# A change to a kernel

A Trainium2 kernel in Tile for eight cores. Each change is traced through the code before it is run; then its result is given, and at the end why.

## The inputs

From the reference program:

~~~python
kernel_name = 'mk_vit_tower_d1_tok_img1024_r4_2ecd1b'
~~~

The reference program's inputs, by name, type and shape, before any split over the cores:

~~~text
x: bfloat16 [32, 96, 96, 3]
L0_tok_W_proj: bfloat16 [256, 768]
L0_tok_b_proj: bfloat16 [256]
L0_tok_pos_emb: bfloat16 [36, 256]
L0_attn_Wq: bfloat16 [256, 256]
L0_attn_Wk: bfloat16 [256, 256]
L0_attn_Wv: bfloat16 [256, 256]
L0_attn_Wo: bfloat16 [256, 256]
L0_ffn_gate_w: bfloat16 [8, 256]
L0_ffn_w1: bfloat16 [8, 256, 704]
L0_ffn_w2: bfloat16 [8, 704, 256]
L0_ffn_w3: bfloat16 [8, 256, 704]
L0_ffn_sw1: bfloat16 [256, 384]
L0_ffn_sw2: bfloat16 [384, 256]
L0_ffn_sw3: bfloat16 [256, 384]
~~~

## The kernel

This version passes the check below.

~~~python
import numpy as np
import ml_dtypes
import concourse.bass as bass
import concourse.tile as tile
from concourse import mybir
from contextlib import ExitStack
from concourse.libnrt import PhysicalAddress, get_dma_mask_from_physical, logical_to_physical_core_id
ACT = mybir.ActivationFunctionType
ALU = mybir.AluOpType
AX = mybir.AxisListType
BF = mybir.dt.bfloat16
F32 = mybir.dt.float32
ALL = ("core_a", "core_b", "hbm")
_WB = dict(SEL=144, MASK=64, MASKE=64, TRI=72, ONE=72, IOTA=256, PAR=3, C256=1, PAD=1)
C = {}
_o = 0
for _k, _v in _WB.items():
    C[_k] = (_o, _o + _v)
    _o += _v
CB_END = _o
def input_shard_spec():
    return {"x": (ALL, None, None, None)}
def _consts():
    c = np.zeros((128, CB_END), np.float32)
    def blk(n):
        return c[:, C[n][0]:C[n][1]]
    p = np.arange(128)
    for n in range(36):
        blk("SEL")[n] = (np.arange(144) % 36 == n)
    blk("SEL")[36] = 1.0
    n = p % 64
    blk("MASK")[:, 0:36] = (n[:, None] <= np.arange(36)[None, :]) & (n[:, None] < 36)
    m = blk("MASKE")
    m[:] = blk("MASK")
    e0 = np.float32(ml_dtypes.bfloat16(2e-6))
    m[n == 36] = e0
    m[n == 37] = 2e-6 - e0
    k = np.arange(72)
    blk("TRI")[:72] = (k[:, None] < k[None, :]) - 256.0 * np.eye(72)
    blk("ONE")[:72] = 1.0
    blk("IOTA")[:] = np.repeat(np.arange(64), 4)[None, :] - 256.0
    blk("PAR")[:, 0] = np.where((p // 16) % 2 == 0, 0.0, -30000.0)
    blk("PAR")[:, 1] = np.where((p // 16) % 2 == 1, 0.0, -30000.0)
    blk("PAR")[:, 2] = np.where(n < 36, 0.0, -30000.0)
    blk("C256")[:] = 1.0 / 256
    return c.astype(ml_dtypes.bfloat16)
def kernel(tc, ins, outs):
    nc = tc.nc
    V, S, P, T = nc.vector, nc.scalar, nc.gpsimd, nc.tensor
    out = outs[0]
    cb_ = _consts()
    cdB = nc.inline_tensor(cb_, name="kconstb")
    with (
        tc.sbuf_pool(name="wts", bufs=1) as wp,
        tc.sbuf_pool(name="act", bufs=1) as sp,
        tc.sbuf_pool(name="rot", bufs=6) as rp,
        tc.psum_pool(name="hps", bufs=1) as hp,
        tc.psum_pool(name="ps", bufs=5) as pp,
    ):
        es = ExitStack()
        es2 = ExitStack()
        es3 = ExitStack()
        es2.enter_context(tc.manual_schedule())
        tp = es.enter_context(tc.psum_pool(name="tps", bufs=1))
        def ps(dt=F32):
            return pp.tile([128, 512 if dt == F32 else 1024], dt, tag="ps", name="ps")
        zer = sp.tile([128, 512], BF, name="zer")
        idt = sp.tile([128, 128], BF, name="idt")
        c256 = sp.tile([128, 1], BF, name="c256")
        c256n = sp.tile([128, 1], BF, name="c256n")
        c256m = sp.tile([128, 128], BF, name="c256m")
        eps5 = sp.tile([128, 1], F32, name="eps5")
        eps = sp.tile([128, 1], F32, name="eps")
        dmy = sp.tile([128, 1], F32, name="dmy")
        cc = sp.tile([128, 2, 256], BF, name="cc")
        V.memset(idt[:], 1.0)
        V.memset(zer[:], 0.0)
        V.memset(eps[:], 1.0)
        V.memset(c256[:], 1.0 / 256)
        V.memset(eps5[:], 1e-5)
        V.memset(c256n[:], -1.0 / 256)
        V.memset(c256m[:], 1.0 / 256)
        every = [sp.tile([72, 8, 256], BF, name=f"every{g}") for g in range(2)]
        xpr = sp.tile([128, 2, 4, 64], BF, name="xpr")
        yr = [sp.tile([128, 256], BF, name=f"yr{i}") for i in range(2)]
        wpn = sp.tile([128, 2, 768], BF, name="wpn")
        wpr = ins["L0_tok_W_proj"].rearrange("(t p) k -> p t k", p=128)
        for hf in range(2):
            nc.sync.dma_start(out=wpn[:, :, hf * 384:(hf + 1) * 384], in_=wpr[:, :, hf * 384:(hf + 1) * 384])
        P.affine_select(out=idt[:], in_=idt[:], compare_op=ALU.is_equal, fill=0.0, base=0, pattern=[[-1, 128]], channel_multiplier=1)
        xt = sp.tile([72, 2, 768], BF, name="xt")
        xr = ins["x"].rearrange("b (h p) (w q) c -> w (b h) p (q c)", p=16, q=16)
        for w in range(6):
            (nc.sync if w < 3 else P).dma_start(
                out=xt[(w % 3) * 24:(w % 3) * 24 + 24, w // 3, :].rearrange("a (p q) -> a p q", p=16), in_=xr[w])
        S.preload_act_table_set("natural_log_exp_and_others")
        wn = {}
        for n in "kqvo":
            wn[n] = sp.tile([128, 2, 256], BF, name=f"wn{n}")
        cst = sp.tile([128, CB_END], BF, name="cst")
        ld = lambda n: nc.sync.dma_start(out=wn[n][:], in_=ins[f"L0_attn_W{n}"].rearrange("(t p) k -> p t k", p=128))
        ld("k")
        ld("q")
        nc.sync.dma_start(out=cst[:], in_=cdB[:, :])
        ld("v")
        ld("o")
        gn = sp.tile([8, 256], BF, name="gn")
        half = (nc.sync.partition_id() % 2) * 4
        nc.sync.dma_start(out=gn[0:4, :], in_=ins["L0_ffn_gate_w"][bass.ds(half, 4), :])
        nc.sync.dma_start(out=gn[4:8, :], in_=ins["L0_ffn_gate_w"][bass.ds(4 - half, 4), :])
        pos = sp.tile([37, 256], BF, name="pos")
        P.dma_start(out=pos[0:36, :], in_=ins["L0_tok_pos_emb"][:, :])
        P.dma_start(out=pos[36:37, :], in_=ins["L0_tok_b_proj"].rearrange("(a d) -> a d", a=1))
        sw1 = wp.tile([128, 2, 384], BF, name="sw1")
        sw3 = wp.tile([128, 2, 384], BF, name="sw3")
        sw2 = wp.tile([128, 3, 256], BF, name="sw2")
        nc.sync.dma_start(out=sw1[:], in_=ins["L0_ffn_sw1"].rearrange("(t p) k -> p t k", p=128))
        nc.sync.dma_start(out=sw3[:], in_=ins["L0_ffn_sw3"].rearrange("(t p) k -> p t k", p=128))
        nc.sync.dma_start(out=sw2[:], in_=ins["L0_ffn_sw2"].rearrange("(t p) k -> p t k", p=128))
        w1a = wp.tile([128, 4, 2, 768], BF, name="w1a")
        w3a = wp.tile([128, 4, 2, 640], BF, name="w3a")
        w2a = wp.tile([128, 4, 6, 256], BF, name="w2a")
        w1d, w3d, w2d = ins["L0_ffn_w1"], ins["L0_ffn_w3"], ins["L0_ffn_w2"]
        def ldw(e, a, b, c, packed):
            v1 = w1d[bass.ds(e, 1)].rearrange("a (t p) k -> p (a t) k", p=128)
            v3 = w3d[bass.ds(e, 1)].rearrange("a (t p) k -> p (a t) k", p=128)
            nc.sync.dma_start(out=a[:, :, 0:704], in_=v1)
            if packed:
                nc.sync.dma_start(out=b[:, :, 0:640], in_=v3[:, :, 0:640])
                nc.sync.dma_start(out=a[:, :, 704:768], in_=v3[:, :, 640:704])
            else:
                nc.sync.dma_start(out=b[:, :, 0:704], in_=v3)
            nc.sync.dma_start(out=c[:, 0:5, :], in_=w2d[bass.ds(e, 1), 0:640].rearrange("a (t p) k -> p (a t) k", p=128))
            nc.sync.dma_start(out=c[0:64, 5, :], in_=w2d[bass.ds(e, 1), 640:704].rearrange("a p k -> p (a k)"))
        for e in range(3):
            ldw(half + e, w1a[:, e], w3a[:, e], w2a[:, e], True)
        hcb = sp.tile([128, 2, 172], BF, name="hcb")
        sq1 = sp.tile([128, 2, 172], BF, name="sq1")
        kT = sp.tile([128, 2, 172], BF, name="kT")
        aa = sp.tile([128, 4, 8, 64], BF, name="aa")
        va = sp.tile([128, 2, 16, 17], BF, name="va")
        mhalf = sp.tile([128, 2], F32, name="mhalf")
        def K(n, rows=slice(0, 128), cols=None):
            lo, hi = C[n]
            if cols is not None:
                lo, hi = lo + cols[0], lo + cols[1]
            return cst[rows, lo:hi]
        ident = idt[:, :]
        hT = [tp.tile([128, 512], F32, name=f"hT{d}") for d in range(2)]
        hpb = hp.tile([128, 512], F32, name="hN0")
        hN = [hpb[0:72, 0:256], hT[0][0:72, 256:512]]
        T.matmul(hT[0][:, :], lhsT=zer[:, 0:128], rhs=zer[:, :], start=True, stop=False, skip_group_check=True)
        T.matmul(hT[1][:, :], lhsT=zer[:, 0:128], rhs=zer[:, :], start=True, stop=False, skip_group_check=True)
        T.matmul(hpb[:, :], lhsT=zer[:, 0:128], rhs=zer[:, :], start=True, stop=False, skip_group_check=True)
        def acc(o, lhsT, rhs):
            T.matmul(o, lhsT=lhsT, rhs=rhs, start=False, stop=False, skip_group_check=True)
        def fill(n):
            for _ in range(n):
                acc(hN[0], zer[:, 0:72], zer[:, 0:256])
        fill(4)
        def arms():
            for arm in tc.SwitchCoreId([mybir.EngineType.Pool]):
                r = arm.logical % 8
                yield arm, r, [logical_to_physical_core_id(arm.logical - r + q, arm.node_id_4, trn_type="TRN2") for q in range(8)]
        def send(arm, phys, r, to, dst, src, sem):
            cc_.remote_dma(dst, src, remote_sem=sem, pid=PhysicalAddress.from_phys(phys[to]).pnc, routing_id=arm.pa.rid,
                           dma_engine_mask=get_dma_mask_from_physical(phys[r], phys[to]))
        def engs(phys, a, b):
            return bin(get_dma_mask_from_physical(phys[a], phys[b])).count("1")
        def swap(dst, src, sem):
            for arm, r, phys in arms():
                send(arm, phys, r, r ^ 1, dst[:], src[:], sem)
                cc_.wait_inc(sem, engs(phys, r ^ 1, r), acquire=[dst[:]])
        P.memset(cc[:], -1.0 / 256)
        for t in (hcb, sq1, kT):
            P.memset(t[:, :, 144:172], 0.0)
        P.memset(va[:, :, :, 16:17], 1.0)
        P.memset(mhalf[:], -0.5)
        P.memset(aa[:, :, :, 36:64], 0.0)
        for g in range(2):
            P.memset(every[g][:], 0.0)
        grp = [list(range(8))]
        cc_ = es3.enter_context(tc.collective(replica_groups=grp, shared_outs=[every[0][:], every[1][:], xpr[:], yr[0][:], yr[1][:]], sems=7))
        psf = sp.tile([37, 1], F32, name="psf")
        psj = sp.tile([37, 256], F32, name="psj")
        posc = sp.tile([37, 256], BF, name="posc")
        parf = sp.tile([128, 3], F32, name="parf")
        wpT = sp.tile([128, 6, 256], BF, name="wpT")
        wpm = sp.tile([128, 8], F32, name="wpm")
        wpU = sp.tile([128, 6, 256], BF, name="wpU")
        woU = sp.tile([128, 2, 256], BF, name="woU")
        def wproj(kk):
            t = ps(BF)
            if kk < 2:
                for k in range(kk * 3, kk * 3 + 3):
                    for e in range(2):
                        acc(hT[1][:, 160 + k:161 + k], wpn[:, e, k * 128:(k + 1) * 128], c256n[:])
                V.tensor_copy(out=wpm[:, kk * 3:kk * 3 + 3], in_=hT[1][:, 160 + kk * 3:163 + kk * 3])
            for j in range(2):
                k = kk * 2 + j
                for e in range(2):
                    T.transpose(t[:, j * 256 + e * 128:j * 256 + e * 128 + 128], wpn[:, e, k * 128:(k + 1) * 128], ident)
            for j in range(2):
                k = kk * 2 + j
                if kk == 1:
                    S.activation(out=wpT[:, k, :], in_=t[:, j * 256:(j + 1) * 256], func=ACT.Identity, bias=wpm[:, k:k + 1])
                else:
                    V.tensor_scalar(out=wpT[:, k, :], in0=t[:, j * 256:(j + 1) * 256], scalar1=wpm[:, k:k + 1], scalar2=None, op0=ALU.add)
            if kk < 2:
                fill(1)
        wproj(0)
        wproj(1)
        xT = sp.tile([128, 6, 144], BF, name="xT")
        for hf in range(2):
            t = ps(BF)
            for g in range(2):
                for j in range(3):
                    T.transpose(t[:, j * 144 + g * 72:j * 144 + g * 72 + 72], xt[:, g, (hf * 3 + j) * 128:(hf * 3 + j + 1) * 128], ident[0:72, 0:72])
            o = xT[:, hf * 3:hf * 3 + 3, :].rearrange("p k (a w) -> p k a w", w=6)
            i = t[:, 0:432].rearrange("p (k w a) -> p k a w", k=3, w=6)
            if hf == 0:
                V.tensor_copy(out=o, in_=i)
            else:
                S.copy(out=o, in_=i)
        wproj(2)
        S.activation(out=psj[:], in_=pos[:], func=ACT.Copy, scale=1.0 / 256, accum_out=psf[:])
        wT = {}
        def wtr(n, eng):
            wT[n] = sp.tile([128, 2, 256], BF, name=f"wT{n}")
            t = ps(BF)
            for k in range(2):
                for e in range(2):
                    T.transpose(t[:, k * 256 + e * 128: k * 256 + e * 128 + 128], wn[n][:, e, k * 128:(k + 1) * 128], ident)
            o = wT[n][:].rearrange("p a b -> p (a b)")
            if eng is S:
                S.copy(out=o, in_=t[:, 0:512])
            else:
                V.tensor_copy(out=o, in_=t[:, 0:512])
        V.tensor_copy(out=parf[:], in_=K("PAR"))
        V.tensor_scalar(out=posc[:], in0=pos[:], scalar1=psf[:, 0:1], scalar2=None, op0=ALU.subtract)
        for e in range(2):
            V.tensor_scalar(out=cc[:, e, e * 128:(e + 1) * 128], in0=ident, scalar1=-1.0 / 256, scalar2=None, op0=ALU.add)
        wtr("k", V)
        wtr("q", S)
        for k in range(6):
            for d in range(2):
                acc(hT[d][:, 0:144], wpT[:, k, d * 128:(d + 1) * 128], xT[:, k, :])
        for d in range(2):
            acc(hT[d][:, 0:144], posc[:, d * 128:(d + 1) * 128], K("SEL", slice(0, 37)))
        def hn_x(g, ks):
            for k in ks:
                acc(hN[g], xT[:, k, g * 72:(g + 1) * 72], wpU[:, k, :])
        def hn_p(g):
            acc(hN[g], K("SEL", slice(0, 37), (0, 72)), pos[:, :])
        S.copy(out=hcb[:, 0, 0:144], in_=hT[0][:, 0:144])
        V.tensor_copy(out=hcb[:, 1, 0:144], in_=hT[1][:, 0:144])
        S.activation(out=sq1[:, 0, 0:144], in_=hcb[:, 0, 0:144], func=ACT.Square)
        V.tensor_tensor(out=sq1[:, 1, 0:144], in0=hcb[:, 1, 0:144], in1=hcb[:, 1, 0:144], op=ALU.mult)
        wtr("v", V)
        kr = sp.tile([128, 2, 144], BF, name="kr")
        lnv = sp.tile([128, 144], F32, name="lnv")
        rb = sp.tile([128, 144], BF, name="rb")
        lns = sp.tile([128, 2], F32, name="lns")
        rn = sp.tile([128, 2], F32, name="rn")
        qr = sp.tile([128, 2, 144], BF, name="qr")
        rbp = sp.tile([128, 2, 144], BF, name="rbp")
        qT = sp.tile([128, 2, 2, 144], BF, name="qT")
        def proj(n):
            t = ps()
            for d in range(2):
                for k in range(2):
                    T.matmul(t[:, d * 144:(d + 1) * 144], lhsT=wT[n][:, k, d * 128:(d + 1) * 128], rhs=hcb[:, k, 0:144], start=(k == 0), stop=(k == 1))
            return t
        tk = proj("k")
        bc = ps()
        for k in range(2):
            T.matmul(bc[:, 0:144], lhsT=c256m[:], rhs=sq1[:, k, 0:144], start=(k == 0), stop=(k == 1))
        tq = proj("q")
        sm = ps()
        for g in range(2):
            for k in range(2):
                for i in range(2):
                    T.matmul(sm[i * 64:(i + 1) * 64, g:g + 1], lhsT=sq1[:, k, (g * 2 + i) * 36:(g * 2 + i) * 36 + 64], rhs=c256[:], start=(k == 0), stop=(k == 1), skip_group_check=True)
        V.tensor_copy(out=kr[:].rearrange("p a b -> p (a b)"), in_=tk[:, 0:288])
        S.activation(out=lnv[:], in_=bc[:, 0:144], func=ACT.Ln, bias=eps5[:, 0:1])
        S.activation(out=rb[:], in_=lnv[:], func=ACT.Exp, scale=-0.5)
        for p_ in range(2):
            S.activation(out=rbp[:, p_, :], in_=lnv[:], func=ACT.Exp, scale=-0.5, bias=parf[:, p_:p_ + 1])
            if p_ == 0:
                S.activation(out=lns[:], in_=sm[:, 0:2], func=ACT.Ln, bias=eps5[:, 0:1])
        S.activation(out=rn[:], in_=lns[:], func=ACT.Exp, scale=-0.5, bias=parf[:, 2:3])
        V.tensor_scalar(out=qr[:].rearrange("p a b -> p (a b)"), in0=tq[:, 0:288], scalar1=0.25, scalar2=None, op0=ALU.mult)
        tv = [ps(), ps()]
        for g in range(2):
            for k in range(2):
                for i in range(2):
                    T.matmul(tv[g][i * 64:(i + 1) * 64, 0:256], lhsT=hcb[:, k, (g * 2 + i) * 36:(g * 2 + i) * 36 + 64], rhs=wT["v"][:, k, :], start=(k == 0), stop=(k == 1), skip_group_check=True)
        V.tensor_tensor(out=kT[:, :, 0:144], in0=kr[:], in1=rb[:].unsqueeze(1).broadcast_to([128, 2, 144]), op=ALU.mult)
        for p_ in range(2):
            V.tensor_tensor(out=qT[:, :, p_, :], in0=qr[:], in1=rbp[:, p_, :].unsqueeze(1).broadcast_to([128, 2, 144]), op=ALU.mult)
        woT = sp.tile([128, 2, 256], BF, name="woT")
        wops = [hpb[:, 256:512], hT[1][:, 256:512]]
        def wot(k):
            for e in range(2):
                acc(wops[k], wn["o"][:, e, k * 128:(k + 1) * 128], cc[:, e, :])
        wot(0)
        for k in range(6, 8):
            for e in range(2):
                src = wn["o"][:, e, (k - 6) * 128:(k - 5) * 128]
                acc(hT[1][:, 160 + k:161 + k], src, c256n[:])
        V.tensor_scalar(out=va[:, 0, :, 0:16], in0=tv[0][:, 0:256].rearrange("p (h d) -> p h d", h=16), scalar1=rn[:, 0:1], scalar2=None, op0=ALU.mult)
        S.activation(out=va[:, 1, :, 0:16], in_=tv[1][:, 0:256].rearrange("p (h d) -> p h d", h=16), func=ACT.Copy, scale=rn[:, 1:2])
        sqa = sp.tile([128, 4, 288], BF, name="sqa")
        mk36 = K("MASK", cols=(0, 36)).unsqueeze(1).broadcast_to([128, 8, 36])
        st = {}
        for rg in (3, 0, 1, 2):
            if rg == 2:
                wot(1)
                fill(1)
            t = ps()
            st[rg] = t
            for g in range(2):
                for d in range(2):
                    for i in range(2):
                        im = g * 2 + i
                        T.matmul(t[i * 64:(i + 1) * 64, (g * 2 + d) * 72:(g * 2 + d + 1) * 72].rearrange("p (a b) -> p a b", a=2),
                                 lhsT=kT[rg * 32:(rg + 1) * 32, d, im * 36:im * 36 + 64],
                                 rhs=qT[rg * 32:(rg + 1) * 32, d, :, im * 36:im * 36 + 36], start=True, stop=True, skip_group_check=True)
        yv = sp.tile([128, 2, 256], BF, name="yv")
        zr = sp.tile([128, 2, 16], F32, name="zr")
        yT = sp.tile([128, 2, 144], BF, name="yT")
        ops, ov = [], []
        for g in range(2):
            o = ps()
            ops.append(o)
            ov.append(o[:, 0:272].rearrange("p (h d) -> p h d", h=16))
            for i in range(2):
                r = slice(i * 64, (i + 1) * 64)
                T.matmul(o[r, 0:272], lhsT=K("MASKE", r), rhs=va[r, g, :, :].rearrange("p h d -> p (h d)"), start=True, stop=False, skip_group_check=True)
        for rg in (3, 0, 1, 2):
            t = st[rg]
            v = sqa[:, rg, :].rearrange("p (a q) -> p a q", a=8)
            if rg == 3:
                V.scalar_tensor_tensor(out=v, in0=t[:, 0:288].rearrange("p (a q) -> p a q", a=8),
                                       scalar=1.0, in1=mk36, op0=ALU.add, op1=ALU.mult)
                P.tensor_tensor(out=aa[:, rg, :, 0:36], in0=v, in1=v, op=ALU.mult)
            else:
                S.activation(out=sqa[:, rg, :], in_=t[:, 0:288], func=ACT.Square, bias=1.0)
                V.tensor_tensor(out=aa[:, rg, :, 0:36], in0=v, in1=mk36, op=ALU.mult)
        S.copy(out=wpm[:, 6:8], in_=hT[1][:, 166:168])
        def addm(o, i, k, eng=V):
            eng.tensor_scalar(out=o, in0=i, scalar1=wpm[:, k:k + 1], scalar2=None, op0=ALU.subtract)
        for k in range(4):
            addm(wpU[:, k, :], wpT[:, k, :], k)
        for k in range(2):
            S.copy(out=woT[:, k, :], in_=wops[k])
        ggs = {(key, e): sp.tile([128, 384], BF, name=f"gg{key}{e}") for key in "op" for e in range(4)}
        P.memset(w2a[64:128, :, 5, :], 0.0)
        for t in ggs.values():
            P.memset(t[64:128, 320:384], 0.0)
        for rg in (0, 1, 3, 2):
            for g in range(2):
                for d in range(2):
                    for par in range(2):
                        for i in range(2):
                            r = slice(i * 64, (i + 1) * 64)
                            hd = d * 8 + rg * 2 + par
                            T.matmul(ov[g][r, hd, :], lhsT=aa[r, rg, g * 4 + d * 2 + par, :], rhs=va[r, g, hd, :],
                                     start=False, stop=True, skip_group_check=True)
        gT = sp.tile([128, 2, 8], BF, name="gT")
        tb = ps(BF)
        for k in range(2):
            T.transpose(tb[:, k * 8:k * 8 + 8], gn[:, k * 128:(k + 1) * 128], ident[0:8, 0:8])
        S.copy(out=gT[:].rearrange("p a b -> p (a b)"), in_=tb[:, 0:16])
        for g in range(2):
            V.reciprocal(out=zr[:, g, :], in_=ov[g][:, :, 16])
        for g in range(2):
            V.tensor_tensor(out=yv[:, g, :].rearrange("p (h d) -> p h d", h=16), in0=ov[g][:, :, 0:16],
                            in1=zr[:, g, :].unsqueeze(2).broadcast_to([128, 16, 16]), op=ALU.mult)
        hn_x(0, range(0, 4))
        tys = []
        for g in range(2):
            hn_x(1, (range(0, 2), range(2, 3))[g])
            ty = ps(BF)
            tys.append(ty)
            for k in range(2):
                T.transpose(ty[:, k * 128:k * 128 + 128], yv[:, g, k * 128:(k + 1) * 128], ident)
        for k in range(2):
            addm(woU[:, k, :], woT[:, k, :], 6 + k)
        for g in range(2):
            ty = tys[g]
            o = yT[:, :, g * 72:(g + 1) * 72].rearrange("p k (a b) -> p k a b", a=2)
            i = ty[:, 0:256].rearrange("p (k a b) -> p k a b", k=2, a=2)[:, :, :, 0:36]
            if g == 0:
                S.copy(out=o, in_=i)
            else:
                V.tensor_copy(out=o, in_=i)
        for k in range(4, 6):
            addm(wpU[:, k, :], wpT[:, k, :], k)
        for d in range(2):
            for k in range(2):
                acc(hT[d][:, 0:144], woT[:, k, d * 128:(d + 1) * 128], yT[:, k, :])
        def hn_o(g):
            for k in range(2):
                acc(hN[g], yT[:, k, g * 72:(g + 1) * 72], woU[:, k, :])
        h2b = sp.tile([128, 2, 144], BF, name="h2b")
        sq2 = sp.tile([128, 2, 144], BF, name="sq2")
        S.copy(out=h2b[:, 0, :], in_=hT[0][:, 0:144])
        V.tensor_copy(out=h2b[:, 1, :], in_=hT[1][:, 0:144])
        S.activation(out=sq2[:, 0, :], in_=h2b[:, 0, :], func=ACT.Square)
        V.tensor_tensor(out=sq2[:, 1, :], in0=h2b[:, 1, :], in1=h2b[:, 1, :], op=ALU.mult)
        hn_o(0)
        hn_x(0, range(4, 6))
        lg = ps()
        for g in range(2):
            for k in range(2):
                T.matmul(lg[0:72, g * 8:(g + 1) * 8], lhsT=h2b[:, k, g * 72:(g + 1) * 72], rhs=gT[:, k, :], start=(k == 0), stop=(k == 1), skip_group_check=True)
        v2 = ps()
        for g in range(2):
            for k in range(2):
                T.matmul(v2[0:72, g:g + 1], lhsT=sq2[:, k, g * 72:(g + 1) * 72], rhs=c256[:], start=(k == 0), stop=(k == 1), skip_group_check=True)
        xq = [ps(BF) for _ in range(2)]
        for g in range(2):
            for k in range(2):
                T.transpose(xq[g][0:72, k * 128:k * 128 + 128], h2b[:, k, g * 72:(g + 1) * 72], ident)
        hn_p(0)
        hn_p(1)
        v2e = sp.tile([72, 2], F32, name="v2e")
        x2 = sp.tile([72, 2, 256], BF, name="x2")
        rs2 = sp.tile([72, 2], F32, name="rs2")
        rsh = sp.tile([72, 2], F32, name="rsh")
        m8 = sp.tile([72, 2, 8], F32, name="m8")
        mk = sp.tile([72, 2, 8], BF, name="mk")
        pm = sp.tile([72, 2, 8], BF, name="pm")
        lgs = sp.tile([72, 2, 8], F32, name="lgs")
        lgv = lg[0:72, 0:16].rearrange("p (a b) -> p a b", a=2)
        for g in range(2):
            V.max(out=m8[:, g, :], in_=lgv[:, g, :])
        V.tensor_tensor(out=mk[:], in0=lgv, in1=m8[:, :, 1:2].broadcast_to([72, 2, 8]), op=ALU.is_ge)
        V.tensor_tensor(out=lgs[:], in0=lgv, in1=m8[:, :, 0:1].broadcast_to([72, 2, 8]), op=ALU.subtract)
        S.activation(out=v2e[:], in_=v2[0:72, 0:2], func=ACT.Ln, bias=eps5[0:72, 0:1])
        S.activation(out=rs2[:], in_=v2e[:], func=ACT.Exp, scale=-0.5)
        S.activation(out=x2[:, 1, :], in_=xq[1][0:72, 0:256], func=ACT.Copy, scale=rs2[:, 1:2])
        S.preload_act_table_set("silu_and_others")
        P.tensor_scalar(out=rsh[:], in0=rs2[:], scalar1=0.5, scalar2=None, op0=ALU.mult)
        pq = ps()
        tri, one = K("TRI", slice(0, 72)), K("ONE", slice(0, 72))
        T.matmul(pq[0:72, 0:8], lhsT=tri, rhs=mk[:, 0, :], start=True, stop=True, skip_group_check=True)
        T.matmul(pq[0:72, 8:16], lhsT=tri, rhs=mk[:, 1, :], start=True, stop=False, skip_group_check=True)
        T.matmul(pq[0:72, 8:16], lhsT=one, rhs=mk[:, 0, :], start=False, stop=True, skip_group_check=True)
        T.matmul(pq[0:1, 16:24], lhsT=one[:, 0:1], rhs=mk[:, 0, :], start=True, stop=False, skip_group_check=True)
        T.matmul(pq[0:1, 16:24], lhsT=one[:, 0:1], rhs=mk[:, 1, :], start=False, stop=True, skip_group_check=True)
        V.tensor_copy(out=pm[:].rearrange("p a b -> p (a b)"), in_=pq[0:72, 0:16])
        V.tensor_scalar(out=x2[:, 0, :], in0=xq[0][0:72, 0:256], scalar1=rs2[:, 0:1], scalar2=None, op0=ALU.mult)
        oh = sp.tile([72, 2, 2, 64, 4], BF, name="oh")
        io = K("IOTA", slice(0, 72)).rearrange("p (s e) -> p s e", e=4)
        def onehot(hf):
            for g in range(2):
                V.tensor_tensor(out=oh[:, hf, g, :, :], in0=pm[:, g, hf * 4:hf * 4 + 4].unsqueeze(1).broadcast_to([72, 64, 4]),
                                in1=io, op=ALU.is_equal)
        onehot(0)
        onehot(1)
        cmax = sp.tile([1, 1], mybir.dt.int32, name="cmax")
        V.tensor_reduce(out=cmax[:], in_=pq[0:1, 16:24], axis=AX.X, op=ALU.max)
        xg = [sp.tile([128, 2, 4, 64], BF, name=f"xg{i}") for i in range(2)]
        def gather(hf):
            for d in range(2):
                t = ps()
                for g in range(2):
                    T.matmul(t[:, 0:256], lhsT=x2[:, g, d * 128:(d + 1) * 128], rhs=oh[:, hf, g, :, :].rearrange("p s e -> p (s e)"), start=(g == 0), stop=(g == 1))
                i = t[:, 0:256].rearrange("p (s e) -> p e s", e=4)
                if d == 1:
                    S.copy(out=xg[hf][:, d, :, :], in_=i)
                else:
                    V.tensor_copy(out=xg[hf][:, d, :, :], in_=i)
        hn_x(1, range(3, 4))
        hn_o(1)
        hn_x(1, range(4, 5))
        x2T = sp.tile([128, 2, 144], BF, name="x2T")
        tx = ps(BF)
        for g in range(2):
            for k in range(2):
                T.transpose(tx[:, k * 144 + g * 72:k * 144 + g * 72 + 72], x2[:, g, k * 128:(k + 1) * 128], ident[0:72, 0:72])
        hn_x(1, range(5, 6))
        gather(0)
        ex = sp.tile([72, 2, 8], F32, name="ex")
        th = sp.tile([72, 2, 8], F32, name="th")
        dn = sp.tile([72, 2, 8], F32, name="dn")
        sme = sp.tile([72, 2], F32, name="sme")
        rsm = sp.tile([72, 2], F32, name="rsm")
        cb = sp.tile([72, 2, 8], BF, name="cb")
        for g in range(2):
            S.activation(out=th[:, g, :], in_=lgs[:, g, :], func=ACT.Tanh, scale=rsh[:, g:g + 1])
        P.tensor_scalar(out=dn[:], in0=th[:], scalar1=-1.0, scalar2=1.0, op0=ALU.mult, op1=ALU.add)
        P.tensor_scalar(out=ex[:], in0=th[:], scalar1=1.0, scalar2=None, op0=ALU.add)
        V.tensor_copy(out=x2T[:].rearrange("p a b -> p (a b)"), in_=tx[:, 0:288])
        gather(1)
        V.reciprocal(out=dn[:], in_=dn[:])
        swap(xpr, xg[1], cc_.sems[0])
        P.tensor_tensor(out=ex[:], in0=ex[:], in1=dn[:], op=ALU.mult)
        V.memset(w1a[0:1, 3, 0, 0:2], 0.0)
        ldw(half + 3, w1a[:, 3], w3a[:, 3], w2a[:, 3], True)
        ysb = [sp.tile([128, 256], BF, name=f"ysb{i}") for i in range(2)]
        ysp = [sp.tile([128, 256], BF, name=f"ysp{i}") for i in range(2)]
        gl = {}
        def ab(key, e, x):
            a = ps()
            b = ps()
            for w, t, n in ((w1a, a, 6), (w3a, b, 5)):
                for j in range(n):
                    for k in range(2):
                        T.matmul(t[:, j * 64:(j + 1) * 64], lhsT=w[:, e, k, j * 128:(j + 1) * 128], rhs=x[:, k, e, :], start=(k == 0), stop=(k == 1))
            sg = rp.tile([128, 432], BF, tag="sil", name="sg")
            gg = ggs[key, e]
            S.activation(out=sg[:, 0:384], in_=a[:, 0:384], func=ACT.Silu)
            V.tensor_tensor(out=gg[:, 0:320], in0=sg[:, 0:320], in1=b[:, 0:320], op=ALU.mult)
            V.tensor_tensor(out=gg[0:64, 320:384], in0=sg[0:64, 320:384], in1=a[64:128, 320:384], op=ALU.mult)
            gl[key, e] = gg
        def yy(key, pr, dst):
            y = ps()
            for j in range(6):
                for i in range(2):
                    T.matmul(y[i * 64:(i + 1) * 64, 0:256], lhsT=gl[key, 2 * pr + i][:, j * 64:(j + 1) * 64], rhs=w2a[:, 2 * pr + i, j, :], start=(j == 0), stop=(j == 5), skip_group_check=True)
            S.copy(out=dst[:], in_=y[:, 0:256])
        ab("o", 0, xg[0])
        V.tensor_reduce(out=sme[:], in_=ex[:], axis=AX.X, op=ALU.add)
        V.reciprocal(out=rsm[:], in_=sme[:])
        sa = ps()
        sb = ps()
        for w, t in ((sw1, sa), (sw3, sb)):
            for j in range(3):
                for k in range(2):
                    T.matmul(t[:, j * 144:(j + 1) * 144], lhsT=w[:, k, j * 128:(j + 1) * 128], rhs=x2T[:, k, :], start=(k == 0), stop=(k == 1))
        ssg = rp.tile([128, 432], BF, tag="sil", name="sg")
        sgg = rp.tile([128, 432], BF, tag="gg", name="gg")
        S.activation(out=ssg[:], in_=sa[:, 0:432], func=ACT.Silu)
        V.tensor_tensor(out=sgg[:], in0=ssg[:], in1=sb[:, 0:432], op=ALU.mult)
        ab("o", 1, xg[0])
        P.tensor_tensor(out=cb[:], in0=ex[:], in1=rsm[:].unsqueeze(2).broadcast_to([72, 2, 8]), op=ALU.mult)
        ohw = sp.tile([72, 2, 2, 64, 4], BF, name="ohw")
        for hf in range(2):
            for g in range(2):
                P.tensor_tensor(out=ohw[:, hf, g, :, :], in0=oh[:, hf, g, :, :], in1=cb[:, g, hf * 4:hf * 4 + 4].unsqueeze(1).broadcast_to([72, 64, 4]), op=ALU.mult)
        ab("p", 0, xpr)
        ab("p", 1, xpr)
        for g in range(2):
            for j in range(3):
                acc(hN[g], sgg[:, j * 144 + g * 72:j * 144 + g * 72 + 72], sw2[:, j, :])
        yy("p", 0, ysp[0])
        swap(yr[0], ysp[0], cc_.sems[1])
        ohT = sp.tile([128, 4, 144], BF, name="ohT")
        t = ps(BF)
        for p_ in range(4):
            for g in range(2):
                for i in range(2):
                    T.transpose(t[i * 64:(i + 1) * 64, p_ * 144 + g * 72:p_ * 144 + g * 72 + 72],
                                ohw[:, p_ // 2, g, :, (p_ % 2) * 2 + i], ident[0:72, 0:72])
        V.tensor_copy(out=ohT[:].rearrange("p a b -> p (a b)"), in_=t[:, 0:576])
        ab("p", 2, xpr)
        ab("p", 3, xpr)
        ab("o", 2, xg[0])
        yy("p", 1, ysp[1])
        swap(yr[1], ysp[1], cc_.sems[2])
        ab("o", 3, xg[0])
        yy("o", 0, ysb[0])
        cnt = nc.values_load(cmax[0:1, 0:1], min_val=0, max_val=144)
        yy("o", 1, ysb[1])
        for g in range(2):
            for pr, src in ((2, yr[0]), (0, ysb[0]), (3, yr[1]), (1, ysb[1])):
                acc(hN[g], ohT[:, pr, g * 72:(g + 1) * 72], src[:])
        mine = [sp.tile([72, 256], BF, name=f"mine{g}") for g in range(2)]
        V.tensor_copy(out=mine[0][:], in_=hN[0])
        S.copy(out=mine[1][:], in_=hN[1])
        with tc.If(cnt > 64, preferred_fallthrough_block=False):
            cbo = sp.tile([72, 2, 8], F32, name="cbo")
            yo = sp.tile([72, 2, 256], BF, name="yo")
            V.tensor_scalar(out=cbo[:], in0=pm[:], scalar1=-192.0, scalar2=None, op0=ALU.is_ge)
            V.tensor_tensor(out=cbo[:], in0=cbo[:], in1=cb[:], op=ALU.mult)
            V.scalar_tensor_tensor(out=cbo[:], in0=pm[:], scalar=0.0, in1=cbo[:], op0=ALU.is_lt, op1=ALU.mult)
            wv = [sp.tile([128, 2, 768], BF, name="wv1"), sp.tile([128, 2, 768], BF, name="wv3"), sp.tile([128, 6, 256], BF, name="wv2")]
            for t in wv[0:2]:
                V.memset(t[:, :, 704:768], 0.0)
            V.memset(wv[2][64:128, 5, :], 0.0)
            with tc.For_i(0, 8) as e:
                ldw((half + e) % 8, *wv, False)
                gs = []
                for h in range(2):
                    a, b = ps(), ps()
                    for w, t in ((wv[0], a), (wv[1], b)):
                        for j in range(3):
                            for k in range(2):
                                T.matmul(t[:, j * 144:(j + 1) * 144], lhsT=w[:, k, (h * 3 + j) * 128:(h * 3 + j + 1) * 128], rhs=x2T[:, k, :], start=(k == 0), stop=(k == 1))
                    sg = rp.tile([128, 432], BF, tag="sil", name="sg")
                    gg = rp.tile([128, 432], BF, tag="gg", name="gg")
                    S.activation(out=sg[:], in_=a[:, 0:432], func=ACT.Silu)
                    V.tensor_tensor(out=gg[:], in0=sg[:], in1=b[:, 0:432], op=ALU.mult)
                    gs.append(gg)
                y = ps()
                for g in range(2):
                    for j in range(6):
                        T.matmul(y[0:72, g * 256:(g + 1) * 256], lhsT=gs[j // 3][:, (j % 3) * 144 + g * 72:(j % 3) * 144 + g * 72 + 72],
                                 rhs=wv[2][:, j, :], start=(j == 0), stop=(j == 5), skip_group_check=True)
                    S.activation(out=yo[:, g, :], in_=y[0:72, g * 256:(g + 1) * 256], func=ACT.Copy, scale=cbo[:, g, bass.ds(e, 1)])
                    acc(hN[g], ident[0:72, 0:72], yo[:, g, :])
            V.tensor_copy(out=mine[0][:], in_=hN[0])
            S.copy(out=mine[1][:], in_=hN[1])
        for g in range(2):
            near, far = cc_.sems[3 + g], cc_.sems[5 + g]
            for arm, r, phys in arms():
                if r:
                    send(arm, phys, r, 0, every[g][:, r, :], mine[g][:], near if r < 4 else far)
                else:
                    cc_.wait_inc(near, sum(engs(phys, q, 0) for q in range(1, 4)), acquire=[every[g][:, 0:4, :]])
                    cc_.wait_inc(far, sum(engs(phys, q, 0) for q in range(4, 8)), acquire=[every[g][:, 4:8, :]])
        of = out.rearrange("b n d -> (b n) d").rearrange("(r g p) d -> p r g d", p=72, g=2)
        nc.sync.dma_start(out=of[:, 0, 0, :], in_=mine[0][:])
        nc.scalar.dma_start(out=of[:, 1:4, 0, :], in_=every[0][:, 1:4, :])
        nc.sync.dma_start(out=of[:, 4:8, 0, :], in_=every[0][:, 4:8, :])
        nc.scalar.dma_start(out=of[:, 0, 1, :], in_=mine[1][:])
        nc.scalar.dma_start(out=of[:, 1:4, 1, :], in_=every[1][:, 1:4, :])
        nc.sync.dma_start(out=of[:, 4:8, 1, :], in_=every[1][:, 4:8, :])
        es3.close()
        es2.close()
        es.close()
~~~

## The check

Each version is built for the chip and then run in the instruction-level simulator with its race detector on. The run must end, and the outputs must be finite and agree with the reference within bounds. A version can fail by a data race, a semaphore race, a deadlock, NaN or inf, wrong values, a read of memory that it has not written, or a refusal by the build. The simulator fills memory that was never written with NaN and refuses most reads of bytes that still belong to an earlier tile. Tile gives a tile its slot at its first write; tiles of one tag take their slots in the order in which the code first writes them, while other ready work may be reordered; a deadlock over slots is found when the kernel is built.

## Change 1, to the kernel above

~~~diff
--- before.py
+++ after.py
@@ -39,8 +39,8 @@
     blk("TRI")[:72] = (k[:, None] < k[None, :]) - 256.0 * np.eye(72)
     blk("ONE")[:72] = 1.0
     blk("IOTA")[:] = np.repeat(np.arange(64), 4)[None, :] - 256.0
-    blk("PAR")[:, 0] = np.where((p // 16) % 2 == 0, 0.0, -30000.0)
-    blk("PAR")[:, 1] = np.where((p // 16) % 2 == 1, 0.0, -30000.0)
+    blk("PAR")[:, 0] = np.where((p // 16) % 2 == 0, 0.25, 0.0)
+    blk("PAR")[:, 1] = np.where((p // 16) % 2 == 1, 0.25, 0.0)
     blk("PAR")[:, 2] = np.where(n < 36, 0.0, -30000.0)
     blk("C256")[:] = 1.0 / 256
     return c.astype(ml_dtypes.bfloat16)
@@ -256,14 +256,13 @@
         V.tensor_copy(out=hcb[:, 1, 0:144], in_=hT[1][:, 0:144])
         S.activation(out=sq1[:, 0, 0:144], in_=hcb[:, 0, 0:144], func=ACT.Square)
         V.tensor_tensor(out=sq1[:, 1, 0:144], in0=hcb[:, 1, 0:144], in1=hcb[:, 1, 0:144], op=ALU.mult)
-        wtr("v", V)
+        wtr("v", S)
         kr = sp.tile([128, 2, 144], BF, name="kr")
         lnv = sp.tile([128, 144], F32, name="lnv")
         rb = sp.tile([128, 144], BF, name="rb")
         lns = sp.tile([128, 2], F32, name="lns")
         rn = sp.tile([128, 2], F32, name="rn")
-        qr = sp.tile([128, 2, 144], BF, name="qr")
-        rbp = sp.tile([128, 2, 144], BF, name="rbp")
+        qr = sp.tile([128, 2, 2, 144], BF, name="qr")
         qT = sp.tile([128, 2, 2, 144], BF, name="qT")
         def proj(n):
             t = ps()
@@ -284,20 +283,19 @@
         V.tensor_copy(out=kr[:].rearrange("p a b -> p (a b)"), in_=tk[:, 0:288])
         S.activation(out=lnv[:], in_=bc[:, 0:144], func=ACT.Ln, bias=eps5[:, 0:1])
         S.activation(out=rb[:], in_=lnv[:], func=ACT.Exp, scale=-0.5)
-        for p_ in range(2):
-            S.activation(out=rbp[:, p_, :], in_=lnv[:], func=ACT.Exp, scale=-0.5, bias=parf[:, p_:p_ + 1])
-            if p_ == 0:
-                S.activation(out=lns[:], in_=sm[:, 0:2], func=ACT.Ln, bias=eps5[:, 0:1])
+        tq3 = tq[:, 0:288].rearrange("p (a b) -> p a b", a=2)
+        V.tensor_scalar(out=qr[:, :, 0, :], in0=tq3, scalar1=parf[:, 0:1], scalar2=None, op0=ALU.mult)
+        S.activation(out=qr[:, :, 1, :], in_=tq3, func=ACT.Copy, scale=parf[:, 1:2])
+        S.activation(out=lns[:], in_=sm[:, 0:2], func=ACT.Ln, bias=eps5[:, 0:1])
         S.activation(out=rn[:], in_=lns[:], func=ACT.Exp, scale=-0.5, bias=parf[:, 2:3])
-        V.tensor_scalar(out=qr[:].rearrange("p a b -> p (a b)"), in0=tq[:, 0:288], scalar1=0.25, scalar2=None, op0=ALU.mult)
         tv = [ps(), ps()]
         for g in range(2):
             for k in range(2):
                 for i in range(2):
                     T.matmul(tv[g][i * 64:(i + 1) * 64, 0:256], lhsT=hcb[:, k, (g * 2 + i) * 36:(g * 2 + i) * 36 + 64], rhs=wT["v"][:, k, :], start=(k == 0), stop=(k == 1), skip_group_check=True)
         V.tensor_tensor(out=kT[:, :, 0:144], in0=kr[:], in1=rb[:].unsqueeze(1).broadcast_to([128, 2, 144]), op=ALU.mult)
-        for p_ in range(2):
-            V.tensor_tensor(out=qT[:, :, p_, :], in0=qr[:], in1=rbp[:, p_, :].unsqueeze(1).broadcast_to([128, 2, 144]), op=ALU.mult)
+        V.tensor_tensor(out=qT[:].rearrange("p a b t -> p (a b) t"), in0=qr[:].rearrange("p a b t -> p (a b) t"),
+                        in1=rb[:].unsqueeze(1).broadcast_to([128, 4, 144]), op=ALU.mult)
         woT = sp.tile([128, 2, 256], BF, name="woT")
         wops = [hpb[:, 256:512], hT[1][:, 256:512]]
         def wot(k):
@@ -373,10 +371,8 @@
             T.transpose(tb[:, k * 8:k * 8 + 8], gn[:, k * 128:(k + 1) * 128], ident[0:8, 0:8])
         S.copy(out=gT[:].rearrange("p a b -> p (a b)"), in_=tb[:, 0:16])
         for g in range(2):
-            V.reciprocal(out=zr[:, g, :], in_=ov[g][:, :, 16])
-        for g in range(2):
             V.tensor_tensor(out=yv[:, g, :].rearrange("p (h d) -> p h d", h=16), in0=ov[g][:, :, 0:16],
-                            in1=zr[:, g, :].unsqueeze(2).broadcast_to([128, 16, 16]), op=ALU.mult)
+                            in1=ov[g][:, :, 16:17].broadcast_to([128, 16, 16]), op=ALU.divide)
         hn_x(0, range(0, 4))
         tys = []
         for g in range(2):
~~~

### Trace

1. The diff, in order.
 - `_consts`: `PAR` columns 0 and 1 go from 0/-30000 to 0.25/0. Column 2 stays.
 - `wtr("v", ...)`: the PSUM-to-SBUF copy into `wT["v"]` moves from V to S, tag `ps`.
 - `qr` grows to `[128, 2, 2, 144]` BF, and `rbp` is removed.
 - The two `rbp` Exp activations are gone. V writes `qr[:, :, 0, :]` and S writes `qr[:, :, 1, :]`, both from `tq`.
 - Two qT products become one V instruction on a `(a b)` view with `rb`.
 - The reciprocal into `zr` is gone. The `yv` product becomes a divide whose in1 is `ov[g][:, :, 16:17]`.

2. `PAR` values. 0.25 and 0 are exact in bf16. `V.tensor_copy(out=parf[:], in_=K("PAR"))` writes all three F32 columns before their uses. Partition 0 gives (0.25, 0), partition 16 gives (0, 0.25), partition 127 gives (0, 0.25) since 127//16 = 7 is odd. Are there other readers of columns 0 and 1? Only the removed Exp bias read them. The `rn` Exp still reads `parf[:, 2:3]`, unchanged. Closed.

3. `wtr("v", S)`. In `wtr`, `if eng is S` selects `S.copy(out=o, in_=t[:, 0:512])`. The source is a BF transpose tile in PSUM; ScalarE may read it in any dtype. The output is SBUF, 512 bf16. On S it follows the Square into `sq1[:, 0]`, which depends on `hcb`, and precedes Ln on `bc`. Could the copy wait on something behind it? It needs only the four transposes of `wn["v"]`, ahead of `proj("k")` on T. No cycle.

4. Slots of tag `ps`, five buffers. Around here: v-transposes, `tk`, `bc`, `tq`, `sm`, then `tv[0]`, `tv[1]`. The first five can be live together. `tv[0]` needs the slot of the v tile, freed by the S copy, whose inputs are already complete. `tv[1]` needs `tk`'s, freed by the `kr` copy on V. V reaches `kr` after the `sq1[:, 1]` product, with no dependence on `tv`. The four score tiles need `bc`, `tq`, `sm` and more. `bc` is freed by Ln on S. `tq` is freed by one V and one S read, and `sm` by the `lns` Ln. S order is copy v, lnv, rb, qr half 1, lns, rn, none waiting for a later T tile. Closed: no slot deadlock.

5. `tq` is read by V and S. Two engines on one bank is a PSUM collision if simultaneous, reads included. The language layer's bank tracker orders any same-bank pair of two engines within a tensor, so V's read is ordered before S's. The S read is behind the `rb` Exp, which waits on nothing V does after this point. No collision and no cycle.

6. Shapes for q. `tq[:, 0:288]` viewed `p (a b)`, a=2 gives `[128, 2, 144]`. Outputs `qr[:, :, 0, :]` and `qr[:, :, 1, :]` are `[128, 2, 144]` with step 288. All 576 elements are written: d=0,p=0 at 0..143, d=0,p=1 at 144..287, d=1,p=0 at 288..431, d=1,p=1 at 432..575. The `(a b)` merge is contiguous. qT row d*2+p receives qr row d*2+p times `rb`, broadcast over 4. Scores read `qT[rows, d, :, ...]`, where the middle index is parity, as before.
 Value: formerly q·0.25·exp(-0.5·lnv + 0 or -30000); now q·(0.25 or 0)·exp(-0.5·lnv). Same product, and zero on the other parity. Copy with a `[128,1]` scale is a form `va` already uses. All operands are SBUF in the V product. Closed.

7. Removed wait content. `rbp` ordered nothing else; `rb` is read by kT, as before, and now by qT, on V after S writes it. `qr` half 1 from S to V is a tracked tile dependency. `zr` is declared with no writer and no reader, so no unwritten byte is read. SBUF: `qr` +576 bytes, `rbp` -576 bytes, balanced.

8. The divide. Is the denominator ever zero? `MASKE` is 64 columns wide, with rows 36 and 37 holding e0 and 2e-6 - e0 in every column. `va[..., 16:17]` is 1.0, so every row of `ov[:, :, 16]` gets at least about 2e-6, padding rows included. The true quotient would be finite and equal to the old product up to rounding. in1 broadcasts `[128, 16, 1]` to `[128, 16, 16]`, shape agreeing with in0.

9. The operands' memory, for the same instruction: `in0=ov[g][:, :, 0:16]`, `in1=ov[g][:, :, 16:17].broadcast_to(...)`. `ov[g]` is a view of `o = ps()`, and `ps` allocates from `pp`, a psum pool. So both tensor inputs are PSUM, the same bank. The Trainium skill's PSUM page states that a VectorE instruction may take at most one tensor input from PSUM, and that the chip, given two, reads the second as zeros. Is in1 a pointer scalar, which would not count? It is not `[P, 1]`: it carries a different value for each of 16 heads, as a tensor stream. Earlier code put the reciprocal into SBUF tile `zr` first, so its product had one PSUM input. Elsewhere, `lgv` is paired with `m8` in SBUF, and `b[:, 0:320]` with `sg` in SBUF; even the `a[64:128]` product takes `sg` in SBUF. The changed line is the only V instruction with two PSUM tensor inputs, and it runs for g=0 and g=1.

10. Consequence. The operands are fixed at build time, so a builder that holds to the hardware rule stops there. If nothing stops it and the second input reads as zeros, the division is by 0 for every element, giving inf or NaN in `yv`, then in `yT` and hT. A simulator that read both faithfully would give right values; the skill gives no support for such a read.

11. Weighing. The q rewrite, the S copy and the slots close. The double PSUM input is certain on every schedule and is met earliest at the build, ahead of any inf. The forecast is a refusal by the build over the operands of the divide, with inf as the next likeliest form.

Verdict before the run: the build refuses it (chance of passing: 10 in 100).

### Result

The version was refused by the build.

~~~text
AssertionError: tensor_tensor: in0 and in1 cannot both be in PSUM; an instruction reads at most one non-scalar input from PSUM (copy one to SBUF first)
~~~

## Trying a fix

Step 9 of the trace already found this fault: the message's in0 and in1 are the `yv` divide's `ov[g][:, :, 0:16]` and the broadcast `ov[g][:, :, 16:17]`, both views of one PSUM tile, against a limit of one non-scalar input. The repair copies the denominators into the idle `zr` in SBUF and keeps the divide.

~~~diff
--- before.py
+++ after.py
@@ -372,6 +372,8 @@
         S.copy(out=gT[:].rearrange("p a b -> p (a b)"), in_=tb[:, 0:16])
         for g in range(2):
+            V.tensor_copy(out=zr[:, g, :], in_=ov[g][:, :, 16])
+        for g in range(2):
             V.tensor_tensor(out=yv[:, g, :].rearrange("p (h d) -> p h d", h=16), in0=ov[g][:, :, 0:16],
-                            in1=ov[g][:, :, 16:17].broadcast_to([128, 16, 16]), op=ALU.divide)
+                            in1=zr[:, g, :].unsqueeze(2).broadcast_to([128, 16, 16]), op=ALU.divide)
         hn_x(0, range(0, 4))
         tys = []
~~~

With `zr` written from column 16 of each `ov[g]`, the divide has one PSUM input and one SBUF input, in the shapes the product of the passing kernel used. `zr` is F32, so the denominator keeps its precision and stays at about 2e-6 or more. No tile or slot is added. The remaining risks are a build that does not take `ALU.divide` in `tensor_tensor`, and a hidden fault in the q rewrite or the moved copy, which the trace found sound. Chance of passing: 82 in 100.

The patched version stopped with an error in the simulator.

~~~text
concourse.bass_interp.WorkerFailure: Worker process crashed during simulation: 1 (exit code 1), 2 (exit code 1), 3 (exit code 1), 4 (exit code 1), 5 (exit code 1), 6 (exit code 1), 7 (exit code 1), 8 (exit code 1)
Worker 1 raised NotImplementedError: DVE TensorTensor wait:S[DVE_88]>=35 out=[dt.bfloat16@yv_420_set:[[512, 128], [1, 256]]] in=[dt.float32@ps_423_set:[[512, 128], [17, 16], [1, 16]], dt.float32@zr_421_set:[[32, 128], [1, 16], [0, 16]]] op=AluOpType.divide  update:S[DVE_88]++1 layer=timed_kernel: divide has no VectorE implementation on trn2 (neuron-cc rejects it); use GpSimd
(The other workers' errors are in this exception's `raised`, and on stderr.)
~~~

### A second try, on top of the first

The first fault is gone: the message lists `ps_423` and `zr_421` as inputs, so one is PSUM and one SBUF. A second fault, which the build's refusal hid, now shows. The first try fell short by keeping `op=ALU.divide`, which the change had set. The named instruction writes 256 bf16 elements of `yv` from 16 heads of 16 with head step 17, and `zr` repeated with step 0: it is the `yv` line. The message says that divide has no VectorE implementation on trn2 and points to GpSimd. That engine cannot read PSUM, where `ov[g]` lies. The repair has to normalise without a divide on V: `V.reciprocal` fills `zr` from column 16, then `ALU.mult` applies it. Both operations are in the version that passed. No other printed line uses divide; the q rewrite and the moved `wtr` copy stay.

~~~diff
--- before.py
+++ after.py
@@ -372,8 +372,8 @@
         S.copy(out=gT[:].rearrange("p a b -> p (a b)"), in_=tb[:, 0:16])
         for g in range(2):
-            V.tensor_copy(out=zr[:, g, :], in_=ov[g][:, :, 16])
+            V.reciprocal(out=zr[:, g, :], in_=ov[g][:, :, 16])
         for g in range(2):
             V.tensor_tensor(out=yv[:, g, :].rearrange("p (h d) -> p h d", h=16), in0=ov[g][:, :, 0:16],
-                            in1=zr[:, g, :].unsqueeze(2).broadcast_to([128, 16, 16]), op=ALU.divide)
+                            in1=zr[:, g, :].unsqueeze(2).broadcast_to([128, 16, 16]), op=ALU.mult)
         hn_x(0, range(0, 4))
         tys = []
~~~

The two instructions now match those of the passing kernel, operands and order included, so neither the PSUM limit nor the missing divide can return. The denominator of at least about 2e-6 keeps the reciprocal finite. The rest of the change remains: masks of 0.25 and 0, `qr` with 576 elements, one product with `rb`, and the v copy on S. Rounding is nearly the same there. A wrong value or a slot fault downstream is the small remaining risk. Chance of passing: 93 in 100.

The patched version passed the check.

The patched version passes, so the one-PSUM-input limit and the missing VectorE divide are both cured, with no order added; it was not run on a chip. It gives up the change's division, since the `yv` lines are again the passing kernel's. The q rewrite and the `wtr("v", S)` move stay, passing together and tested by no run alone. No other printed line needs mending.

## Why change 1 failed

Two rules decide the case. The Trainium skill's PSUM page allows a VectorE instruction at most one tensor input from PSUM, and a broadcast that carries 16 values per partition is still a tensor. The simulator's message in the first try gives the second rule: VectorE on trn2 has no divide, wherever the operands lie. The two rules are separate, so moving in1 to SBUF met the first and left the second.

Before the change, `V.reciprocal` into the SBUF tile `zr` protected these lines from both. It took the denominators out of PSUM, and it left only a multiplication for the product.

On a chip. The build refuses this version, so no program exists and nothing reaches a chip.

The trace in hindsight. The forecast of a refusal over the divide's operands was right, for the actual cause, and step 9 decided it. The trace missed the second fault: it checked the divide's values, shapes and operand memory, but not whether VectorE has the operation. Step 8's finite quotient was therefore not enough. Step 10's remark that a simulator which read both inputs faithfully would give right values does not hold here, because the simulator stops at the divide even with one PSUM input.

The patched version differs from the failing one only in the `zr` and `yv` lines. So the `PAR` values, the split `qr` writes, the merged `qT` product and the moved v copy passed together, which bears out the outcome of steps 2 to 6.

To carry over. When an edit drops an intermediate tile and feeds its source straight into a two-input VectorE instruction, trace both tensor inputs to their pools: at most one may be in PSUM, and a broadcast view with several values per partition still counts. Then check that the engine has the new operation at all: VectorE on trn2 has no divide, so use a reciprocal followed by a multiplication there.
